# A change to a kernel

A Trainium2 kernel in raw Bass. Each change is traced through the code before it is run; then its result is given, and at the end why.

## The inputs

From the reference program:

~~~python
kernel_name = 'mk_gnn_resnorm_d4_gnn_r32_a93b61'
~~~

The reference program's inputs, by name, type and shape:

~~~text
x: float32 [3125, 256]
src: int32 [50000]
dst: int32 [50000]
edge_attr_50: float32 [50000, 50]
edge_type_2: int32 [50000]
edge_weight: float32 [50000]
L1_gnn_query: float32 [64, 256]
L1_gnn_gate_w1: float32 [512, 256]
L1_gnn_gate_b1: float32 [256]
L1_gnn_gate_w2: float32 [256, 256]
L1_gnn_gate_b2: float32 [256]
L1_gnn_W1: float32 [2, 768, 512]
L1_gnn_q1: float32 [512, 4]
L1_gnn_k1: float32 [512, 4]
L1_gnn_b1: float32 [512]
L1_gnn_W2: float32 [2, 512, 512]
L1_gnn_q2: float32 [512, 4]
L1_gnn_k2: float32 [512, 4]
L1_gnn_b2: float32 [512]
L1_gnn_W3: float32 [2, 512, 128]
L1_gnn_q3: float32 [128, 1]
L1_gnn_k3: float32 [128, 1]
L1_gnn_b3: float32 [128]
L1_gnn_proj_w: float32 [128, 256]
L1_gnn_proj_b: float32 [256]
L2_gnn_aw_W: float32 [256, 256]
L2_gnn_aw_b: float32 [256]
L2_gnn_m1_W: float32 [50, 256]
L2_gnn_m1_b: float32 [256]
L2_gnn_m2_W: float32 [256, 256]
L2_gnn_m2_b: float32 [256]
L2_gnn_o1_W: float32 [256, 256]
L2_gnn_o1_b: float32 [256]
L2_gnn_o2_W: float32 [256, 256]
L2_gnn_o2_b: float32 [256]
L3_gnn_W: float32 [256, 256]
L3_gnn_b: float32 [256]
~~~

## The kernel

This version passes the check below. Parts that the changes do not touch are left out, as marked.

~~~python
from contextlib import ExitStack
import numpy as np
import concourse.bass as bass
from concourse import mybir
F32 = mybir.dt.float32
I32 = mybir.dt.int32
ALU = mybir.AluOpType
ACT = mybir.ActivationFunctionType
AX = mybir.AxisListType
N, E, D = 3125, 50000, 256
P = 125
NT, ET = N // P, E // P
# ... lines 13 to 15 left out
R = 2 * K
KH = R // 2
# ... lines 18 to 28 left out
KS = -(-STEPS // U) * U
NODE_SHIFT = 0.5 / P - 0.5
T = 12
# ... lines 32 to 35 left out
ROUND = 12582912.0
PI_SAFE = 3.1415925
BIG = 1.0e30
def host_constants():
# ... lines 40 to 50 left out
    part, heads = np.arange(H4), np.zeros((H4, 8 + T), np.float32)
# ... lines 52 to 70 left out
    def sem(self, name):
        self.sems.append(self.nc.alloc_semaphore(f"{self.phase}_{name}"))
        return self.sems[-1]
EP, EF = 125, 400
SUBS = 4
WIN = 8
NF = 4
BATCH, NBATCH = 25, 5
SPLIT = 13
def layer0_list(nc, mem, dr, col, turns, wk):
# ... lines 81 to 87 left out
    carry, fresh, rank, place, chunk = (mem.sb(n, [EP, EF]) for n in ("carry", "fresh", "rank", "place", "chunk"))
# ... lines 89 to 95 left out
    NTB = BATCH * SUBS
    inchunk = mem.sb("inchunk", [T100, NTB, WIN])
    picked = [mem.sb(f"picked{q}", [T100, NTB, 64]) for q in range(2)]
    valued = [mem.sb(f"valued{q}", [T100, NTB, WIN, NF]) for q in range(2)]
# ... lines 100 to 106 left out
    psk = mem.ps("k")
    later = [score_buffers(mem, 2, wk[0], 4, psk[:, 0:256]), score_buffers(mem, 3, wk[1], 1, psk[:, 256:512])]
    weights_in, scores, scores_kept = mem.sem("weights_in"), mem.sem("scores"), mem.sem("scores_kept")
# ... lines 110 to 113 left out
    vec = nc.vector
# ... lines 115 to 120 left out
    with nc.Block() as block:
        @block.sync
        def _(sp):
            for t, name in ((raw["src"], "src"), (raw["dst"], "dst"), (th, "edge_weight")):
                sp.dma_start(t[:], dr[name].rearrange("(p f) -> p f", p=EP)).then_inc(landed, 16)
            for t, name in ((ident, "c_ident"), (tri, "c_tri"), (iota, "c_iota")):
                sp.dma_start(t[:], dr[name]).then_inc(landed, 16)
            for n, sc in zip((2, 3), later):
                score_load(nc, sp, sc, dr[f"W{n}_t"], dr[f"L1_gnn_k{n}"], dr[f"L1_gnn_q{n}"], weights_in)
            sp.wait_ge(rho_copied, 2)
            sp.dma_start(dr["rho"].rearrange("(a p) r -> p a r", p=100), rh[:]).then_inc(stored, 16)
            sp.wait_ge(stored, 16)
        @block.vector
        def _(dve):
# ... lines 135 to 240 left out
            def gather(b):
                for h in range(2):
# ... lines 243 to 250 left out
                    for r in range(n):
                        here = flat[:, bass.ds(starts[r], WIN * NF)]
# ... lines 253 to 283 left out
        def _(act):
            act.wait_ge(angles, 1)
            nc.scalar.activation(sn[:], y1[:], ACT.Sin).then_inc(sines, 1)
            nc.scalar.activation(cs[:], y2[:], ACT.Sin).then_inc(sines, 1)
            act.wait_ge(scores, 1)
            for sc in later:
                n = sc["blocks"] * 2 * 2 * sc["heads"]
                nc.scalar.copy(sc["wk"][:].rearrange("p b r s -> p (b r s)"), sc["psk"][:, 0:n]).then_inc(scores_kept, 1)
            act.wait_ge(scores_kept, 2)
            for n in range(6):
                act.wait_ge(turned, n + 1)
                nc.scalar.copy(tp[:, n, :].rearrange("e (p s) -> e s p", s=SUBS),
                               pst[n % 2][0:T100, 0:SUBS * EP].rearrange("e (s p) -> e s p", s=SUBS)).then_inc(copied, 1)
            for n in range(2):
                act.wait_ge(rho_turned, n + 1)
                nc.scalar.copy(rh[:, 4 * n:4 * n + 4, :].rearrange("p a r -> p (a r)"), pst[n][0:100, :]).then_inc(rho_copied, 1)
        @block.tensor
        def _(pe):
# ... lines 302 to 311 left out
            last.then_inc(scores, 1)
# ... lines 313 to 339 left out
def layer0_turn(nc, mem, dr, col, turns, mt):
# ... lines 341 to 365 left out
    vec = nc.vector
    W2 = G // 2 * KH
    blocks = (slice(0, KH), slice(KH, R))
    def flat(ap):
        return ap.rearrange("p n r -> p (n r)")
    with nc.Block() as block:
# ... lines 372 to 397 left out
        def _(dve):
# ... lines 399 to 428 left out
            def grow_x(k, q, lv, h):
                dve.wait_ge(sems["z_made"], k * (2 * (LV - 1)) + 2 * lv - 1 + h)
                here = xc[q][:, h].rearrange("p o n r -> p (o n r)")
                vec.tensor_tensor(here, psz[h][:, 0:2 * W2], here, ALU.add).then_inc(sems["x_grown"], 1)
# ... lines 433 to 495 left out
        def _(act):
# ... lines 497 to 500 left out
            def copy_y(k, n, q):
                rows = blocks[1] if n == LV - 1 else slice(0, R)
                for h in range(2):
                    act.wait_ge(sems["y_made"], k * (2 * LV) + 2 * n + h + 1)
                    to = xc[q][rows, h, 0] if n == 0 else ysb[rows, h]
                    nc.scalar.copy(flat(to), psy[h][rows, 0:W2]).then_inc(sems["y_copied"], 1)
            def fill(k, q):
                act.wait_ge(sems["x_grown"], k * (2 * (LV - 2)) + 2 * LV - 2)
                for b in blocks:
                    nc.scalar.copy(full[b, :, b].rearrange("p (h n) r -> p h n r", h=2), xc[q][b, :, 0]).then_inc(sems["full_made"], 1)
                for h in range(2):
                    act.wait_ge(sems["z_made"], k * (2 * (LV - 1)) + 2 * (LV - 1) - 1 + h)
                    nc.scalar.copy(full[blocks[1], 2 * h:2 * h + 2, blocks[0]],
                                   psz[h][blocks[1], 0:W2].rearrange("p (n r) -> p n r", r=KH)).then_inc(sems["full_made"], 1)
            def copy_r(k, c):
                act.wait_ge(sems["r_made"], k * G + c + 1)
                nc.scalar.copy(rs[:], psr[:, 0:D]).then_inc(sems["r_copied"], 1)
# ... lines 518 to 630 left out
    k["place"], k["value"] = mem.sb("k_place", [P, ET], I32), mem.sb("k_value", [P, ET, 2], I32)
# ... lines 632 to 637 left out
def edge_order(nc, mem, dr, keep):
# ... lines 639 to 659 left out
    cont, single, both = mem.sb("cont", [4, KS + 1]), mem.sb("single", [4, KS]), mem.sb("both", [4, 2, KS])
    heads = mem.sb("heads2", [H4, 8 + T])
# ... lines 662 to 671 left out
    vec = nc.vector
    def tiles(name):
        return dr[name].rearrange("(c p l) -> p c l", p=EC, l=P)
    with nc.Block() as block:
        @block.sync
        def _(sp):
            for n, t in list(ints.items()) + [("edge_weight", ew)]:
                sp.dma_start(t[:], tiles(n)).then_inc(landed, 16)
            sp.dma_start(ident[:], dr["c_ident"]).then_inc(landed, 16)
            sp.dma_start(tri[:], dr["c_tri"]).then_inc(landed, 16)
            sp.dma_start(iota[:], dr["c_iota"]).then_inc(landed, 16)
            sp.dma_start(column[:], dr["c_column"]).then_inc(landed, 16)
            sp.dma_start(heads[:], dr["c_heads"]).then_inc(landed, 16)
            sp.wait_ge(floats, 1)
            with nc.allow_non_contiguous_dma(reason="one word per edge tile"):
                sp.dma_start(dr["ends"].rearrange("(c p) -> p c", p=EC), f["dst"][:, :, P - 1]).then_inc(stored, 16)
            sp.wait_ge(stored, 16)
            sp.dma_start(lasts[:], dr["ends"].partition_broadcast(P)).then_inc(back, 16)
            sp.wait_ge(blank, 1)
            for name, w in (("qe", 8), ("qe1", 2)):
                sp.dma_start(dr[name][0:E, :].rearrange("(p r) s -> p (r s)", p=P), zeros[:, 0:E // P * w]).then_inc(stored, 16)
            for r in range(3):
                sp.wait_ge(masked, r + 1)
                sp.dma_start(dr["masks"][r * NR:(r + 1) * NR].rearrange("s p c -> p s c"), mrow[:]).then_inc(mask_out, 16)
            sp.wait_ge(mask_out, 48)
            sp.wait_ge(stored, 48)
        @block.gpsimd
        def _(pool):
            pool.wait_ge(found, 1)
            for t in range(NT):
                nc.gpsimd.indirect_dma_start(
                    out=near_i[:, t, :], out_offset=None, in_=dr["dst"].rearrange("(e l) -> e l", l=P),
                    in_offset=bass.IndirectOffsetOnAxis(ap=tile_i[:, t:t + 1], axis=0)).then_inc(near_in, 16)
        @block.vector
        def _(dve):
# ... lines 707 to 714 left out
            vec.tensor_scalar(node[:], iota[0:P, 0:NT], float(P), column[0:P, 0:1], ALU.mult, ALU.add)
# ... lines 716 to 723 left out
            for b in range(0, NT, NB):
# ... lines 725 to 727 left out
                vec.tensor_reduce(tile_of[:, b:b + NB], less[:], AX.X, ALU.add)
                dve.drain()
            vec.tensor_scalar(clamped[:], tile_of[:], float(ET - 1), None, ALU.min)
# ... lines 731 to 735 left out
            vec.scalar_tensor_tensor(row[:], f["edge_type_2"][:], float(N), f["src"][:], ALU.mult, ALU.add)
            vec.tensor_scalar(d1[:], fd[:], 1.0, None, ALU.add)
            vec.tensor_scalar(lo[:], fd[:, :, 0], 1.0 / P, NODE_SHIFT, ALU.mult, ALU.add)
            vec.tensor_scalar(hi[:], fd[:, :, P - 1], 1.0 / P, NODE_SHIFT, ALU.mult, ALU.add)
            dve.drain()
            vec.tensor_scalar(lo[:], lo[:], ROUND, -ROUND, ALU.add, ALU.add)
            vec.tensor_scalar(hi[:], hi[:], ROUND, -ROUND, ALU.add, ALU.add)
# ... lines 743 to 753 left out
            vec.tensor_scalar(tmp[:], tmp[:], ROUND, None, ALU.add)
            dve.drain()
            vec.tensor_scalar(tmp[:], tmp[:], -ROUND, None, ALU.add)
            vec.tensor_scalar(ew[:], ew[:], float(np.float32(np.pi / 10.0)), float(np.pi / 2), ALU.mult, ALU.add)
# ... lines 758 to 771 left out
            for c in range(NEC):
                vec.tensor_scalar(at_or_past[:, c], iota[0:EC, 0:KS], start[:, c:c + 1], None, ALU.is_ge)
                vec.tensor_scalar(gapb[:, c], one[:, c], gap[:, c:c + 1], None, ALU.mult)
                vec.tensor_scalar(eid[:, c], one[:, c], column[0:EC, 0:1], float(EC * c - 1), ALU.add, ALU.add)
# ... lines 776 to 783 left out
            for n, dst in enumerate((nk, valid, steps, None, None, keep["cut"], None)):
# ... lines 785 to 788 left out
                elif n == 1:
# ... lines 790 to 792 left out
                    vec.tensor_scalar(valid[:], valid[:], float(1 - NT), float(NT - 1), ALU.mult, ALU.add)
# ... lines 794 to 800 left out
                    vec.tensor_scalar(apart[:], apart[:], float(NT), float(NT), ALU.mult, ALU.min)
                    dve.drain()
                    vec.tensor_tensor(keep["part"][:], apart[:], ends_of[:, :, :, 0], ALU.max)
                elif n == 2:
                    vec.scalar_tensor_tensor(steps[:], nk[:], -float(P), ps, ALU.mult, ALU.add).then_inc(taken, 1)
                    dve.drain()
                    vec.tensor_scalar(keep["dloc"][:, 0:KS], steps[:], -1.0, None, ALU.add)
                    vec.tensor_scalar(spread[:], steps[:].rearrange("p (s t) -> p s t", t=T).unsqueeze(2).broadcast_to(
# ... lines 809 to 825 left out
            for sums, op in ((lower, ALU.is_lt), (equal, ALU.is_equal)):
                for b in range(0, NT, NB):
# ... lines 828 to 830 left out
                    vec.tensor_reduce(sums[:, b:b + NB], less[:, :, 0:P], AX.X, ALU.add)
                    dve.drain()
            vec.scalar_tensor_tensor(lower[:], tile_of[:], float(P), lower[:], ALU.mult, ALU.add)
            vec.tensor_scalar(equal[:], equal[:], 0.0, None, ALU.is_gt)
            vec.tensor_scalar(node[:], node[:], float(E), None, ALU.add)
# ... lines 836 to 863 left out
            for r in range(3):
# ... lines 865 to 867 left out
                for at, edge in ((P + 1, 0), (2 * P + 1, P - 1)):
                    vec.tensor_tensor(differ[:], dl, dl[:, :, edge:edge + 1].broadcast_to([H4, NR, P]), ALU.not_equal)
# ... lines 870 to 876 left out
                vec.tensor_tensor(differ[:], iota[0:H4, 0:P].unsqueeze(1).broadcast_to([H4, NR, P]),
                                  dl[:, :, 0:1].broadcast_to([H4, NR, P]), ALU.is_equal)
                dve.drain()
                vec.tensor_scalar(mrow[:, :, 3 * P + 1:MW], differ[:], heads[:, 8:9], None, ALU.mult)
# ... lines 881 to 883 left out
        def _(act):
            act.wait_ge(cosine, 1)
            nc.scalar.activation(cut[:], ew[:], ACT.Sin).then_inc(cosine, 1)
# ... lines 887 to 921 left out
def gate_weights(mem):
    return dict(pr=projection_buffers(mem, 6, 512, 4), gw1=mem.sb("gw1", [128, 4, D]), gw2=mem.sb("gw2", [128, 2, D]),
                gb1=mem.sb("gb1", [128, 2]), gb2=mem.sb("gb2", [128, 2]), gc=mem.sb("gc", [128, 2]),
                qc=mem.sb("qc", [128, 2]), qb=mem.sb("qb", [128, 2, P]), xb=mem.sb("xb", [P, 2, 512]),
                kb=mem.sb("kb", [P, 2, 8]))
def source_order(nc, mem, dr, keep, gate):
    src, tile, lane = mem.sb("src", [P, ET]), mem.sb("tile", [P, ET]), mem.sb("lane", [P, ET])
    hot, running = mem.sb("hot", [P, NT, ET]), mem.sb("running", [P, NT, ET])
    before, count, base = mem.sb("before", [P, NT]), mem.sb("count", [P, NT]), mem.sb("base", [P, NT])
    place, step = mem.sb("place", [P, ET]), mem.sb("step", [P, ET])
    need, wide, ends = mem.sb("need", [NT, 1]), mem.sb("wide", [NT, P]), mem.sb("ends", [NT, 1])
    past = mem.sb("past", [NT, KS])
    blank = mem.sb("blank", [P, KS, 2], I32)
    iota, tri, ones = mem.sb("iota", [128, 512]), mem.sb("tri", [128, 128]), mem.sb("ones", [P, P])
    ps_lanes, ps_total, ps_first, ps_end, ps_step = (mem.ps(n) for n in ("lanes", "total", "first", "end", "step"))
    landed, blanked, cleared, counted, totals, spread, started, passed, listed = (mem.sem(n) for n in (
        "landed", "blanked", "cleared", "counted", "totals", "spread", "begun", "passed", "listed"))
# ... lines 939 to 944 stand in the diff
        @block.sync
        def _(sp):
            sp.dma_start(iota[:], dr["c_iota"]).then_inc(landed, 16)
            sp.dma_start(tri[:], dr["c_tri"]).then_inc(landed, 16)
            with nc.allow_non_contiguous_dma(reason="short vectors"):
                sp.dma_start(gate["qc"][:], dr["L1_gnn_query"][0].rearrange("(b p) -> p b", p=128)).then_inc(weights_in, 16)
                sp.dma_start(gate["gb1"][:], dr["L1_gnn_gate_b1"].rearrange("(b p) -> p b", p=128)).then_inc(weights_in, 16)
                sp.dma_start(gate["gb2"][:], dr["L1_gnn_gate_b2"].rearrange("(b p) -> p b", p=128)).then_inc(weights_in, 16)
            sp.dma_start(gate["gw1"][:], dr["L1_gnn_gate_w1"].rearrange("(b p) o -> p b o", p=128)).then_inc(weights_in, 16)
            sp.dma_start(gate["gw2"][:], dr["L1_gnn_gate_w2"].rearrange("(b p) o -> p b o", p=128)).then_inc(weights_in, 16)
            projection_load(nc, sp, pr, dr["L1_gnn_W1"], dr["W1_t"], dr["L1_gnn_k1"], dr["L1_gnn_q1"], weights_in)
            sp.wait_ge(blanked, 1)
            sp.dma_start(dr["grouped"].rearrange("(p s) c -> p (s c)", p=P), blank[:].rearrange("p s c -> p (s c)")).then_inc(
                cleared, 16)
            sp.wait_ge(cleared, 16)
            sp.wait_ge(weights_in, 16 * LOADS)
        @block.tensor
        def _(pe):
# ... lines 963 to 972 left out
            for o in range(2):
                for b in range(2):
                    last = mm(pr["psk"][:, 128 + o:129 + o], gate["gw1"][:, 2 + b, 128 * o:128 * o + 128], gate["qc"][:, b:b + 1],
                              start=(b == 0), stop=(b == 1))
            last.then_inc(gate_c, 1)
            pe.wait_ge(query_rows, 1)
            for r in range(2):
                for b in range(2):
                    mm(pr["psx"][r][0:P, :], gate["qb"][:, b, :], pr["w"][:, 2 + b, r, :], start=(b == 0), stop=(b == 1))
            score_weights(nc, pr).then_inc(scores, 1)
            pe.wait_ge(scaled, 1)
            for r in range(2):
                for b in range(2):
                    last = mm(pr["psk"][0:P, 256 + 8 * r:264 + 8 * r], gate["qb"][:, b, :], pr["wk"][:, 2 + b, r, :],
                              start=(b == 0), stop=(b == 1))
            last.then_inc(bias_made, 1)
        @block.vector
        def _(dve):
# ... lines 991 to 998 left out
            vec.tensor_scalar(tile[:], src[:], 1.0 / P, NODE_SHIFT, ALU.mult, ALU.add)
            vec.tensor_copy(keep["value"][:, :, 0], keep["dst_tile"][:])
            dve.drain()
            vec.tensor_scalar(tile[:], tile[:], ROUND, -ROUND, ALU.add, ALU.add)
            dve.wait_ge(landed, 32)
            dve.drain()
            vec.tensor_tensor(hot[:], tile[:].unsqueeze(1).broadcast_to([P, NT, ET]),
                              iota[0:P, 0:NT].unsqueeze(2).broadcast_to([P, NT, ET]), ALU.is_equal)
            vec.scalar_tensor_tensor(lane[:], tile[:], -float(P), src[:], ALU.mult, ALU.add)
            dve.drain()
            flat = hot[:].rearrange("p b t -> p (b t)")
            vec.tensor_tensor_scan(running[:].rearrange("p b t -> p (b t)"), flat, flat, 0.0, ALU.add, ALU.max)
            vec.tensor_copy(keep["value"][:, :, 1], lane[:])
            dve.drain()
            vec.tensor_copy(before[:, 1:NT], running[:, 0:NT - 1, ET - 1])
            dve.drain()
            vec.tensor_tensor(count[:], running[:, :, ET - 1], before[:], ALU.subtract)
# ... lines 1016 to 1020 left out
            vec.tensor_scalar(need[:], need[:], ROUND, -ROUND, ALU.add, ALU.add)
            dve.drain()
            vec.tensor_scalar(wide[:], ones[0:NT, 0:P], need[:, 0:1], None, ALU.mult)
            dve.drain()
            dve.nop().then_inc(spread, 1)
            dve.wait_ge(started, 1)
            vec.tensor_tensor(ends[:], ps_end[0:NT, 0:1], need[:], ALU.add)
            vec.tensor_scalar(base[:], ps_first[0:P, 0:NT], float(P), -1.0, ALU.mult, ALU.add)
            dve.drain()
            vec.tensor_scalar(past[:], iota[0:NT, 0:KS], ends[:, 0:1], None, ALU.is_ge)
            vec.tensor_tensor(base[:], base[:], before[:], ALU.subtract)
            dve.drain()
            dve.nop().then_inc(passed, 1)
            dve.wait_ge(weights_in, 16 * LOADS)
            for b in range(2):
                vec.tensor_scalar(gate["qb"][:, b, :], wide_ones[:], gate["qc"][:, b:b + 1], None, ALU.mult)
            dve.drain()
# ... lines 1038 to 1072 stand in the diff
            out=dr["grouped"], out_offset=bass.IndirectOffsetOnAxis(ap=keep["place"][:, t:t + 1], axis=0),
            in_=keep["value"][:, t, :], in_offset=None).then_inc(sem, 16)
def put_queries(nc, qe, keep, t, qsb, sem):
    nc.gpsimd.indirect_dma_start(
        out=qe, out_offset=bass.IndirectOffsetOnAxis(ap=keep["q_row"][:, t:t + 1], axis=0),
        in_=qsb[:, t].rearrange("p r h -> p (r h)"), in_offset=None).then_inc(sem, 16)
def node_tiles(nc, keep, first, count):
    _, tiles = nc.values_load_multi_w_load_instructions(
        keep["nk"][0:1, bass.ds(first, count)], engines=(mybir.EngineType.DVE,), min_val=0, max_val=NT - 1,
        skip_runtime_bounds_check_because="node tiles of steps are made on chip within 0 and NT - 1")
    return tiles
def part_tiles(nc, keep, s, engine):
    parts = T // HF
    _, values = nc.values_load_multi_w_load_instructions(
        keep["part"][:].rearrange("o s p -> o (s p)")[:, bass.ds(s * parts, parts)], engines=(engine,), min_val=0, max_val=NT,
        skip_runtime_bounds_check_because="parts are made on chip as tile numbers below NT, or NT")
    return values
def attention(nc, mem, dr, keep, agg, heads, width, layer, coming):
    H, W = heads, width // heads
    F, HT, PART = H * (W + 1), heads * T, P * 2 * heads
# ... lines 1093 to 1110 left out
    hot = mem.sb("hot", [H4, 8 + T])
    ones, zero = mem.sb("ones4", [4, 1]), mem.sb("zero", [P, 1])
    sc, al = mem.sb("sc", [P, H, T]), mem.sb("al", [P, H, T])
    both, dw = mem.sb("both", [HT, 2 * P]), mem.sb("dw", [HT, P + 1])
# ... lines 1115 to 1133 left out
    vec, mm = nc.vector, nc.tensor.matmul
    PARTS = T // HF
    coming_in = nm("coming_in")
    with nc.Block() as block:
        @block.gpsimd
        def _(pool):
            for c in range(NEC):
                nc.gpsimd.indirect_dma_start(
                    out=first[:, c].rearrange("p r h -> p (r h)"), out_offset=None, in_=q_table,
                    in_offset=bass.IndirectOffsetOnAxis(ap=keep["first"][:, c:c + 1], axis=0)).then_inc(first_in, 16)
            for step in range(STEPS):
                q, j = step // T % 3, step % T
                if step >= 3 * T and step % HF == 0:
                    pool.wait_ge(summed, step - 2 * T + HF)
                nc.gpsimd.indirect_dma_start(
                    out=gx[:, q, j, :], out_offset=None, in_=table, in_offset=bass.IndirectOffsetOnAxis(
                        ap=keep["row_step"][:, step:step + 1], axis=0)).then_inc(x_in[q], 16)
        @block.sync
        def _(sp):
# ... lines 1153 to 1157 left out
            sp.dma_start(hot[:], dr["c_heads"]).then_inc(landed, 16)
# ... lines 1159 to 1194 left out
        def _(act):
# ... lines 1196 to 1198 left out
            def scale(s, q):
                act.wait_ge(weights_made, s + 1)
                for j in range(T):
                    for h in range(H - 1 if j < shared * HF else H):
                        here = gx[:, q, j, h * (W + 1):(h + 1) * (W + 1)]
                        last = nc.scalar.activation(here, here, ACT.Copy, scale=wt[q][:, h, j:j + 1])
                    last.then_inc(acted, 1)
            act.wait_ge(blank, 1)
            for h in range(H):
                act.wait_ge(q_summed, h + 1)
                nc.scalar.copy(qs[:, :, h], psw[h % 2][0:P, 0:KS]).then_inc(q_taken, 1)
            nc.scalar.activation(agg[:, 0:spread_tiles, 0:F], zero[:].unsqueeze(2).broadcast_to([P, spread_tiles, F]),
# ... lines 1211 to 1221 left out
        def _(pe):
# ... lines 1223 to 1227 left out
            def list_ends(s):
                pe.wait_ge(ends_made, s + 1)
                pe.nop().then_inc(held, 1)
                for n in range(2):
                    last = mm(psc[0:H, n * T:n * T + T], lhs[:, n, :], hot[0:HT, 8:8 + T], start=True, stop=True)
# ... lines 1233 to 1248 left out
            def sums(s, q, p, together):
                n = s * T + p * HF
                for j in range(HF):
# ... lines 1252 to 1259 left out
                    for half in range(banks):
                        at = p * HF + j
                        last = mm(psa[b][0:P, half, 0:BF], sel[:, 0, p, j, :], gx[:, q, at, half * BF:(half + 1) * BF],
# ... lines 1263 to 1305 left out
        def _(dve):
# ... lines 1307 to 1340 left out
            def spread_in_tiles(s, q, landings):
# ... lines 1342 to 1347 left out
                vec.tensor_tensor(lhs[:], hot[0:HT, 0:H].unsqueeze(1).broadcast_to([HT, 2, H]),
                                  both[:, P - 1:P + 1].unsqueeze(2).broadcast_to([HT, 2, H]), ALU.mult).then_inc(ends_made, 1)
            def spread_over_tiles(s):
                here = bass.ds(s * T, T)
                dve.wait_ge(ends_listed, s + 1)
                vec.tensor_tensor_scan(state_f[:, bass.ds(s * T + 1, T)], keep["ntile"][0:H, 0, here], psc[0:H, 0:T],
                                       state_f[:, bass.ds(s * T, 1)], ALU.add, ALU.max)
                vec.tensor_tensor_scan(state_b[:, T - 1::-1], keep["ntile"][0:H, 1, here],
# ... lines 1356 to 1360 left out
                vec.tensor_tensor(wide[:], carry[:].unsqueeze(2).broadcast_to([H, 2, H, T]),
                                  ident[0:H, 0:H].unsqueeze(1).unsqueeze(3).broadcast_to([H, 2, H, T]), ALU.mult).then_inc(
# ... lines 1363 to 1389 left out
            def last_head(s, q, p, loads=False):
                tiles = None
                if p < shared:
                    here = gx[:, q, p * HF:p * HF + HF, (H - 1) * (W + 1):F]
# ... lines 1394 to 1405 left out
            def add(n, b, tile, steps):
                dve.wait_ge(summed, n + steps + T)
                here = agg[:, bass.ds(tile, 1), 0:F].rearrange("p o (b f) -> p (o b) f", b=banks)
                vec.tensor_tensor(here, psa[b][0:P, :, 0:BF], here, ALU.add).then_inc(added, steps)
                dve.drain()
            def grow_and_add(n, tile, steps):
                dve.wait_ge(summed, n + steps + T)
                here = agg[:, bass.ds(tile, 1), 0:F].rearrange("p o f -> p (o f)")
# ... lines 1414 to 1471 left out
def rows(ap, t, base=0):
# ... lines 1473 to 1478 left out
    vec = nc.vector
# ... lines 1480 to 1489 left out
    vec = nc.vector
# ... lines 1491 to 1494 left out
def projection_buffers(mem, blocks, width, heads):
    outs = width // 128
    return dict(blocks=blocks, width=width, heads=heads, outs=outs,
                w=mem.sb("w", [128, blocks, 2, width]), wt=mem.sb("wt", [128, outs, 2, blocks * 128]),
                qk=mem.sb("qk", [128, outs, 2, heads]), wk=mem.sb("wk", [128, blocks, 2, 2 * heads]),
                psx=[mem.ps(f"x{r}") for r in range(2)], psk=mem.ps("k"))
def score_buffers(mem, n, wk, heads, psk):
    outs = {4: 4, 1: 1}[heads]
    return dict(blocks=4, heads=heads, outs=outs, wk=wk, psk=psk, wt=mem.sb(f"wt{n}", [128, outs, 2, 512]),
                qk=mem.sb(f"qk{n}", [128, outs, 2, heads]))
# ... lines 1505 to 1518 left out
def score_weights(nc, pr):
    heads, outs = pr["heads"], pr["outs"]
# ... lines 1521 to 1524 left out
                last = nc.tensor.matmul(pr["psk"][:, at:at + 2 * heads], pr["wt"][:, o, r, b * 128:b * 128 + 128],
                                        pr["qk"][:, o].rearrange("p s h -> p (s h)"), start=(o == 0),
                                        stop=(o == outs - 1))
    return last
def take_score_weights(nc, pr):
    n = pr["blocks"] * 2 * 2 * pr["heads"]
    return nc.vector.tensor_copy(pr["wk"][:].rearrange("p b r s -> p (b r s)"), pr["psk"][:, 0:n])
def table_row(pr, xsb, r):
    H, W = pr["heads"], pr["width"] // pr["heads"]
# ... lines 1534 to 1537 left out
def nodes_gate(nc, mem, dr, keep, mt, gate):
    LAST, GN, RING = len(GROUPS) - 1, 4, 3
    pr, gw1, gw2, gc, gb2, xb, kb = (gate[n] for n in ("pr", "gw1", "gw2", "gc", "gb2", "xb", "kb"))
    psx = [pr["psx"], [mem.ps(f"x{r}b") for r in range(2)]]
# ... lines 1542 to 1558 left out
    vec, mm = nc.vector, nc.tensor.matmul
# ... lines 1560 to 1565 left out
    with nc.Block() as block:
# ... lines 1567 to 1616 left out
        def _(pool):
            nc.gpsimd.memset(power[:], -0.5).then_inc(powered, 1)
            pool.wait_ge(powered, 1)
            def root(g):
                pool.wait_ge(var_made, g + 1)
                nc.gpsimd.tensor_tensor(rsd[:, tiles(g)], var[:, tiles(g)], power[:, 0:len(GROUPS[g])], ALU.pow).then_inc(
                    rsd_made, 1)
            root(0)
            root(1)
            for g in range(LAST + 1):
                for j, t in enumerate(GROUPS[g]):
                    if j == min(2, len(GROUPS[g]) - 1) and g + 2 <= LAST:
                        root(g + 2)
                    group_edges(nc, pool, dr, keep, range(6 * t, 6 * t + 6), grouped)
                    pool.wait_ge(taken, t + 1)
                    put_queries(nc, dr["qe"], keep, t, qsb, put)
            pool.wait_ge(grouped, 16 * 6 * NT)
            pool.wait_ge(put, 16 * NT)
        @block.tensor
        def _(pe):
# ... lines 1637 to 1677 left out
            def table(t):
# ... lines 1679 to 1682 left out
                blocks = [(x0t[:, g % 2, 0, at:at + P], 0), (x0t[:, g % 2, 1, at:at + P], 1), (x1t[:, g % 2, 0, at:at + P], 4),
# ... lines 1684 to 1713 left out
        def _(act):
            def take_x1(g):
# ... lines 1716 to 1719 left out
                nc.scalar.copy(x1t[:, g % 2, :, 0:n], psg[:, :, 0:n]).then_inc(x1t_made, 1)
# ... lines 1721 to 1726 left out
            def gate(g):
# ... lines 1728 to 1734 left out
            def take_x0(g):
# ... lines 1736 to 1739 left out
                nc.scalar.copy(x0[:, 0:n].rearrange("p t c -> p (t c)"), psg[0:P].rearrange("p b c -> p (b c)")[:, 0:n * D]).then_inc(
# ... lines 1741 to 1747 left out
        def _(dve):
            def residual(k):
# ... lines 1750 to 1752 left out
                here = slice(some.start, some.stop)
                vec.tensor_tensor(xn[:, here], psy[0:P, 0:len(some), :], xn[:, here], ALU.add).then_inc(y_taken, 1)
# ... lines 1755 to 1768 left out
            def gate(g):
# ... lines 1770 to 1775 left out
            def take(t):
# ... lines 1777 to 1782 left out
                scores = pr["psk"][0:P, 0:16].rearrange("p (r s) -> p r s", r=2)
# ... lines 1784 to 1813 left out
def nodes_attend(nc, mem, dr, keep, agg, bias, w, wk, width, heads, first):
    F, H = width, heads
    FW, RING, RAW, AHEAD = F + H, 3, 4, 3
    pr = dict(w=w, wk=wk, heads=H, width=F, psx=[mem.ps(f"x{r}") for r in range(2)], psk=mem.ps("k"))
    psx = [pr["psx"], [mem.ps(f"x{r}b") for r in range(2)]]
    psk, pst = [pr["psk"], mem.ps("kb")], [mem.ps(f"t{q}") for q in range(2)]
# ... lines 1820 to 1831 left out
    vec, mm = nc.vector, nc.tensor.matmul
    xw = (dr["xw"] if H == 4 else dr["xw1"]).rearrange("(r n) c -> n r c", r=2)
    SCATTERS, BEFORE = (3, 6 * NT) if first else (2, 9 * NT)
    with nc.Block() as block:
# ... lines 1836 to 1858 left out
        def _(pool):
            for t in range(NT):
                group_edges(nc, pool, dr, keep, range(BEFORE + SCATTERS * t, BEFORE + SCATTERS * (t + 1)), grouped)
                pool.wait_ge(taken, t + 1)
                put_queries(nc, dr["qe" if H == 4 else "qe1"], keep, t, qsb, put)
            pool.wait_ge(grouped, 16 * SCATTERS * NT)
            pool.wait_ge(put, 16 * NT)
# ... lines 1866 to 1901 left out
        def _(act):
# ... lines 1903 to 1908 left out
            def take_rest(t):
                if H == 4:
# ... lines 1911 to 1913 left out
                    nc.scalar.copy(table_row(pr, xsb[:, t % RING], 1)[:, :, 0:F // H], heads_of(pr, psx[t % 2][1][0:P, 0:F])).then_inc(
# ... lines 1915 to 1940 left out
        def _(dve):
            def attend(t):
                here = agg[:, t, 0:4 * 129].rearrange("p (h c) -> p h c", c=129)
# ... lines 1944 to 1959 left out
            def take(t):
# ... lines 1961 to 1967 left out
                scores = psk[t % 2][0:P, 0:4 * H].rearrange("p (r s) -> p r s", r=2)
# ... lines 1969 to 1995 left out
def nodes_mix(nc, mem, dr, keep, agg, weights):
# ... lines 1997 to 2003 left out
    xa, xb = mem.sb("xa", [P, NT, D]), mem.sb("xb", [P, NT, D])
# ... lines 2005 to 2014 left out
    vec, mm = nc.vector, nc.tensor.matmul
# ... lines 2016 to 2019 left out
    with nc.Block() as block:
        @block.sync
        def _(sp):
            for g in range(LAST + 1):
                if g:
                    sp.wait_ge(x_in, 32 * g)
                sp.dma_start(xa[:, tiles(g)], by_node("x0", g)).then_inc(x_in, 16)
                sp.dma_start(xb[:, tiles(g)], by_node("x1", g)).then_inc(x_in, 16)
            for g in range(LAST + 1):
                sp.wait_ge(x2_made, g + 1)
                sp.dma_start(by_node("x2", g), xa[:, tiles(g)]).then_inc(x2_out, 16)
                sp.wait_ge(h2_made, g + 1)
                sp.dma_start(by_node("h2", g), hsb[:, g % 2, 0:len(GROUPS[g])]).then_inc(h2_out[g % 2], 16)
            sp.wait_ge(x2_out, 16 * (LAST + 1))
            sp.wait_ge(h2_out[0], 16 * (LAST // 2 + 1))
            sp.wait_ge(h2_out[1], 16 * ((LAST + 1) // 2))
        @block.gpsimd
        def _(pool):
            nc.gpsimd.memset(power[:], -0.5).then_inc(powered, 1)
            pool.wait_ge(powered, 1)
            def root(out, x, g, made, done):
                n = len(GROUPS[g])
                pool.wait_ge(made, g + 1)
                nc.gpsimd.tensor_tensor(out[:, tiles(g)], x[:, tiles(g)], power[:, 0:n], ALU.pow).then_inc(done, 1)
            at = iter(range(11 * NT, 14 * NT))
            for n in range(6):
                group_edges(nc, pool, dr, keep, (next(at),), grouped)
            for g in range(LAST + 1):
                root(inv, ssm, g, squared, inv_made)
                for n in range(4):
                    group_edges(nc, pool, dr, keep, (next(at),), grouped)
                root(rsd, var, g, var_made, rsd_made)
                for n in range(4):
                    group_edges(nc, pool, dr, keep, (next(at),), grouped)
            group_edges(nc, pool, dr, keep, at, grouped)
            pool.wait_ge(grouped, 16 * 3 * NT)
# ... lines 2056 to 2107 left out
        def _(act):
            def take_turned(g):
                n = len(GROUPS[g]) * P
                act.wait_ge(turned, g + 1)
                if g >= 2:
                    act.wait_ge(o_made, g - 1)
                nc.scalar.activation(ht[:, g % 2, 0:n], pst[:, 0:n], ACT.Relu).then_inc(ht_made, 1)
            def take_table(g):
                n = len(GROUPS[g])
                act.wait_ge(x2_turned, g + 1)
                if g:
                    act.wait_ge(table, g)
                nc.scalar.copy(x2t[:, :, 0:n * P], psu[:, :, 0:n * P]).then_inc(x2t_made, 1)
            take_turned(0)
            take_turned(1)
            for g in range(LAST + 2):
                if g + 1 < LAST:
                    take_turned(g + 2)
                if g:
                    take_table(g - 1)
        @block.vector
        def _(dve):
# ... lines 2130 to 2145 left out
            def take_table(g):
# ... lines 2147 to 2150 left out
                vec.tensor_tensor(hsb[:, g % 2, 0:n], psh[0:P, 0:n, :], ab[:].unsqueeze(1).broadcast_to([P, n, D]), ALU.add).then_inc(
# ... lines 2152 to 2198 left out
    _, values = nc.values_load_multi_w_load_instructions(
        keep["part"][:].rearrange("o s p -> o (s p)")[:, bass.ds(first, count)], engines=(engine,), min_val=0, max_val=NT,
        skip_runtime_bounds_check_because="parts are made on chip as tile numbers below NT, or NT")
# ... lines 2202 to 2213 left out
def filter_sum(nc, mem, dr, keep, agg, coming):
# ... lines 2215 to 2221 left out
    half = mem.sb("half", [128, 1])
# ... lines 2223 to 2231 left out
    e_in, hot_in = ([mem.sem(f"{n}{q}") for q in range(2)] for n in ("e", "hot"))
    coming_in = mem.sem("coming_in")
    vec, mm = nc.vector, nc.tensor.matmul
# ... lines 2235 to 2244 left out
    with nc.Block() as block:
        @block.gpsimd
        def _(pool):
            for step in range(STEPS):
                j, n = step % HF, step // HF
                if j == 0 and n >= LAP:
                    pool.wait_ge(ms_made, n - LAP + 1)
                nc.gpsimd.indirect_dma_start(
                    out=gx[:, n % LAP, j, :], out_offset=None, in_=dr["h2"], in_offset=bass.IndirectOffsetOnAxis(
                        ap=keep["src_step"][:, step:step + 1], axis=0)).then_inc(x_in[n % LAP], 16)
# ... lines 2255 to 2336 left out
        def _(act):
            def log(parts):
# ... lines 2339 to 2344 left out
                for x, lg, made in parts[::-1]:
                    nc.scalar.activation(lg[:], lg[:], ACT.Ln, scale=0.5, bias=half[0:lg.shape[0], :]).then_inc(made, 1)
# ... lines 2347 to 2362 left out
        def _(dve):
# ... lines 2364 to 2370 left out
            def make_f2(i, r):
                if runs(i, r):
                    dve.wait_ge(filt, i * LAP + r + 1)
                    vec.tensor_tensor(f2[r % 2][:], ps2[0:P], mb[:].unsqueeze(1).broadcast_to([P, HF, D]), ALU.add).then_inc(
# ... lines 2375 to 2382 left out
            def add(i, r, tile):
                def one(to, j):
                    here = agg[:, bass.ds(to, 1), 0:D].rearrange("p o f -> p (o f)")
# ... lines 2386 to 2419 left out
def nodes_filter(nc, mem, dr, keep, agg, weights):
# ... lines 2421 to 2424 left out
    half = mem.sb("half", [128, 1])
# ... lines 2426 to 2436 left out
    vec, mm = nc.vector, nc.tensor.matmul
# ... lines 2438 to 2441 left out
    with nc.Block() as block:
        @block.sync
        def _(sp):
            for g in range(LAST + 1):
                if g:
                    sp.wait_ge(x_in, 16 * g)
                sp.dma_start(xr[:, tiles(g)], by_node("x2", g)).then_inc(x_in, 16)
            for g in range(LAST + 1):
                sp.wait_ge(x3_made, g + 1)
                sp.dma_start(by_node("x3", g), xr[:, tiles(g)]).then_inc(x3_out, 16)
                sp.wait_ge(h3_made, g + 1)
                sp.dma_start(by_node("h3", g), hs[:, g % 2, 0:len(GROUPS[g])]).then_inc(h3_out[g % 2], 16)
            sp.wait_ge(x3_out, 16 * (LAST + 1))
            sp.wait_ge(h3_out[0], 16 * (LAST // 2 + 1))
            sp.wait_ge(h3_out[1], 16 * ((LAST + 1) // 2))
        @block.gpsimd
        def _(pool):
            nc.gpsimd.memset(power[:], -0.5).then_inc(powered, 1)
            pool.wait_ge(powered, 1)
            group_edges(nc, pool, dr, keep, range(14 * NT, 14 * NT + 8), grouped)
            for g in range(LAST + 1):
                pool.wait_ge(var_made, g + 1)
                nc.gpsimd.tensor_tensor(rsd[:, tiles(g)], var[:, tiles(g)], power[:, 0:len(GROUPS[g])], ALU.pow).then_inc(
                    rsd_made, 1)
                group_edges(nc, pool, dr, keep, range(14 * NT + 8 + 6 * g, 14 * NT + 14 + 6 * g), grouped)
            pool.wait_ge(grouped, 16 * 50)
# ... lines 2468 to 2527 left out
        def _(act):
            nc.scalar.preload_act_table_set("natural_log_exp_and_others")
            act.wait_ge(blank, 1)
            def take_turned(g):
# ... lines 2532 to 2535 left out
                nc.scalar.copy(at[:, :, 0:n], psa[:, :, 0:n]).then_inc(at_made, 1)
            def log(g):
# ... lines 2538 to 2543 left out
                nc.scalar.activation(lg[:, :, 0:n], lg[:, :, 0:n], ACT.Ln, scale=0.5, bias=half[:]).then_inc(log_made, 1)
            def take_rows(g):
# ... lines 2546 to 2549 left out
                nc.scalar.copy(x3t[:, :, 0:n], psa[:, :, 0:n]).then_inc(x3t_made, 1)
# ... lines 2551 to 2561 left out
        def _(dve):
# ... lines 2563 to 2601 left out
            def take_table(g):
# ... lines 2603 to 2606 left out
                vec.tensor_tensor(hs[:, g % 2, 0:n, 0:D], psh[0:P, 0:n, :], b3[:].unsqueeze(1).broadcast_to([P, n, D]), ALU.add).then_inc(
# ... lines 2608 to 2622 left out
def source_mean(nc, mem, dr, keep, agg):
    W, RING = D + 1, 4
# ... lines 2625 to 2637 left out
    vec = nc.vector
# ... lines 2639 to 2641 left out
    with nc.Block() as block:
        @block.sync
        def _(sp):
            sp.dma_start(grouped[:].rearrange("p s c -> p (s c)"), dr["grouped"].rearrange("(p s) c -> p (s c)", p=P)).then_inc(
                listed, 16)
            sp.dma_start(iota[:], dr["c_iota"]).then_inc(landed, 16)
            sp.dma_start(x3[:], by_node("x3")).then_inc(x3_in, 16)
            for g in range(NT // GROUP):
                sp.wait_ge(made, g + 1)
                tiles = slice(g * GROUP, (g + 1) * GROUP)
                sp.dma_start(by_node("out")[:, tiles], res[:, tiles]).then_inc(done, 16)
            sp.wait_ge(done, 16 * (NT // GROUP))
        @block.gpsimd
        def _(pool):
            pool.wait_ge(listed, 16)
            for step in range(STEPS):
                h, j = step // HF, step % HF
                if h >= RING and j == 0:
                    pool.wait_ge(summed, (h - RING + 2) * HF)
                nc.gpsimd.indirect_dma_start(
                    out=gx[:, h % RING, j, :], out_offset=None, in_=dr["h3"], in_offset=bass.IndirectOffsetOnAxis(
                        ap=grouped[:, step, 0:1], axis=0)).then_inc(x_in[h % RING], 16)
        @block.tensor
        def _(pe):
            pe.nop().then_inc(summed, HF)
            def sums(h, i, q):
                pe.wait_ge(sel_made, h + 1)
                pe.wait_ge(added, h + 1)
                pe.wait_ge(x_in[q], i * (16 * HF) + 16 * HF)
                for j in range(HF):
                    nc.tensor.matmul(pss[q % 2][0:P, j, 0:W], sel[:, q % 2, j, :], gx[:, q, j, :], start=True,
                                     stop=True).then_inc(summed, 1)
            with pe.Fori(0, TURNS) as i:
                for q in range(RING):
                    sums(i * RING + q, i, q)
            for q in range(LEFT):
                sums(TURNS * RING + q, TURNS, q)
        @block.scalar
        def _(act):
            act.wait_ge(var_made, 1)
            nc.scalar.activation(root[:], root[:], ACT.Sqrt).then_inc(root_made, 1)
        @block.vector
        def _(dve):
# ... lines 2685 to 2688 left out
            def add(h, q):
# ... lines 2690 to 2692 left out
                for j in range(HF):
                    dve.wait_ge(summed, h * HF + (HF + j + 1))
                    here = agg[:, bass.ds(tiles[j], 1), 0:W].rearrange("p o f -> p (o f)")
# ... lines 2696 to 2737 left out
def build(nc, dr):
# ... lines 2739 to 2747 left out
    with phase("keep") as keeper:
        mt = keeper.sb("mt", [128, 2, D])
        wk = [keeper.sb(f"wk{n}", [128, 4, 2, 2 * heads]) for n, heads in ((2, 4), (3, 1))]
# ... lines 2751 to 2757 left out
        keep = edge_lists(keeper)
# ... lines 2759 to 2762 left out
        with phase("weights") as held:
            gate = gate_weights(held)
# ... lines 2765 to 2769 left out
        for n, width, heads in ((1, 512, 4), (2, 128, 1)):
# ... lines 2771 to 2812 left out
~~~

## The check

Each version is built for the chip and then run in the instruction-level simulator with its race detector on. The run must end, and the outputs must be finite and agree with the reference within bounds. A version can fail by a data race, a semaphore race, a deadlock, NaN or inf, wrong values, a read of memory that it has not written, or a refusal by the build. The simulator fills memory that was never written with NaN and refuses most reads of bytes that still belong to an earlier tile.

## Change 1, to the kernel above

~~~diff
--- before.py
+++ after.py
@@ -939,6 +939,8 @@
     weights_in, gate_c, scores, query_rows, scaled, bias_made = (mem.sem(n) for n in (
         "weights_in", "gate_c", "scores", "query_rows", "scaled", "bias_made"))
     wide_ones = mem.sb("wide_ones", [128, P])
+    scores_kept, based, valued = mem.sem("scores_kept"), mem.sem("based"), mem.sem("valued")
+    DV = 16
     vec, mm, pr = nc.vector, nc.tensor.matmul, gate["pr"]
     LOADS = PROJECTION_LOADS + 5
     with nc.Block() as block:
@@ -1038,35 +1040,59 @@
             dve.nop().then_inc(query_rows, 1)
             vec.tensor_tensor(base[:], ps_lanes[0:P, 0:NT], base[:], ALU.add)
             dve.drain()
-            vec.tensor_tensor(running[:], running[:], base[:].unsqueeze(2).broadcast_to([P, NT, ET]), ALU.add)
-            dve.drain()
-            vec.tensor_tensor(running[:], running[:], hot[:], ALU.mult)
+            dve.nop().then_inc(based, 1)
+            here = running[:, 0:DV, :]
+            vec.tensor_tensor(here, here, base[:, 0:DV].unsqueeze(2).broadcast_to([P, DV, ET]), ALU.add)
+            dve.drain()
+            vec.tensor_tensor(here, here, hot[:, 0:DV, :], ALU.mult)
+            dve.wait_ge(valued, 1)
             dve.wait_ge(listed, 1)
             vec.tensor_scalar(keep["bucket"][:], ps_step[0:1, 0:KS], float(NT - 1), None, ALU.min)
-            dve.wait_ge(gate_c, 1)
+            dve.drain()
+            left = NT
+            while left > 2:
+                half = left // 2
+                vec.tensor_tensor(running[:, 0:half, :], running[:, 0:half, :], running[:, left - half:left, :], ALU.add)
+                dve.drain()
+                left -= half
+            vec.tensor_tensor(place[:], running[:, 0, :], running[:, 1, :], ALU.add)
+            dve.drain()
+            vec.tensor_scalar(step[:], place[:], 1.0 / P, NODE_SHIFT, ALU.mult, ALU.add)
+            dve.drain()
+            vec.tensor_scalar(step[:], step[:], ROUND, -ROUND, ALU.add, ALU.add)
+            dve.drain()
+            vec.scalar_tensor_tensor(place[:], step[:], -float(P), place[:], ALU.mult, ALU.add)
+            dve.drain()
+            vec.scalar_tensor_tensor(keep["place"][:], place[:], float(KS), step[:], ALU.mult, ALU.add)
             dve.wait_ge(scores, 1)
             vec.tensor_tensor(gate["gc"][:], pr["psk"][:, 128:130], gate["gb1"][:], ALU.add)
-            take_score_weights(nc, pr)
-            dve.drain()
+            dve.drain()
+        @block.gpsimd
+        def _(pool):
+            pool.wait_ge(based, 1)
+            here = running[:, DV:NT, :]
+            nc.gpsimd.tensor_tensor(here, here, base[:, DV:NT].unsqueeze(2).broadcast_to([P, NT - DV, ET]), ALU.add)
+            pool.drain()
+            nc.gpsimd.tensor_tensor(here, here, hot[:, DV:NT, :], ALU.mult).then_inc(valued, 1)
+        @block.scalar
+        def _(act):
+            act.wait_ge(scores, 1)
+            n = pr["blocks"] * 2 * 2 * pr["heads"]
+            nc.scalar.copy(pr["wk"][:].rearrange("p b r s -> p (b r s)"), pr["psk"][:, 0:n]).then_inc(scores_kept, 1)
+            act.wait_ge(query_rows, 1)
+            act.wait_ge(scores_kept, 1)
             for b in range(2):
-                vec.tensor_scalar(pr["w"][:, 4 + b], pr["w"][:, 4 + b], gate["qc"][:, b:b + 1], None, ALU.mult)
-                vec.tensor_scalar(pr["wk"][:, 4 + b], pr["wk"][:, 4 + b], gate["qc"][:, b:b + 1], None, ALU.mult)
-            dve.drain()
-            dve.nop().then_inc(scaled, 1)
-            vec.tensor_reduce(place[:], running[:].rearrange("p b t -> p t b"), AX.X, ALU.add)
-            dve.drain()
-            vec.tensor_scalar(step[:], place[:], 1.0 / P, NODE_SHIFT, ALU.mult, ALU.add)
-            dve.drain()
-            vec.tensor_scalar(step[:], step[:], ROUND, -ROUND, ALU.add, ALU.add)
-            dve.drain()
-            vec.scalar_tensor_tensor(place[:], step[:], -float(P), place[:], ALU.mult, ALU.add)
-            dve.drain()
-            vec.scalar_tensor_tensor(keep["place"][:], place[:], float(KS), step[:], ALU.mult, ALU.add)
-            dve.wait_ge(bias_made, 1)
+                for r in range(2):
+                    nc.scalar.mul(pr["w"][:, 4 + b, r], pr["w"][:, 4 + b, r], gate["qc"][:, b:b + 1])
+                last = nc.scalar.mul(pr["wk"][:, 4 + b].rearrange("p r s -> p (r s)"), pr["wk"][:, 4 + b].rearrange("p r s -> p (r s)"),
+                                     gate["qc"][:, b:b + 1])
+            act.drain()
+            act.nop().then_inc(scaled, 1)
             for r in range(2):
-                vec.tensor_copy(gate["xb"][:, r, :], pr["psx"][r][0:P, :])
-            vec.tensor_copy(gate["kb"][:].rearrange("p r s -> p (r s)"), pr["psk"][0:P, 256:272])
-            dve.drain()
+                nc.scalar.copy(gate["xb"][:, r, :], pr["psx"][r][0:P, :])
+            act.wait_ge(bias_made, 1)
+            nc.scalar.copy(gate["kb"][:].rearrange("p r s -> p (r s)"), pr["psk"][0:P, 256:272])
+            act.drain()
 def group_edges(nc, pool, dr, keep, tiles, sem):
     for t in tiles:
         nc.gpsimd.indirect_dma_start(
~~~

### Trace

1. The diff, hunk by hunk.
 - Hunk 1: semaphores `scores_kept`, `based`, `valued`; `DV = 16`.
 - Hunk 2, vector: `dve.nop().then_inc(based, 1)`. The add of `base` and product with `hot` cover `running[:, 0:16, :]`. A wait on `valued` follows, then a halving sum replaces the `tensor_reduce`. `place`, `step` and `keep["place"]` move up. The `gate_c` wait goes, and `gc` is made last.
 - Hunk 2, new gpsimd body: the add and product for `running[:, 16:25, :]`.
 - Hunk 2, new scalar body: copies `psk[:, 0:n]` into `wk`, scales `w` and `wk` blocks 4 and 5, signals `scaled`, and copies `xb` and `kb`. The vector lines for these go, with their `bias_made` wait.

2. Shapes. N=3125 and P=125 give NT=25; E=50000 gives ET=400. The vector engine takes planes 0..15 and gpsimd takes 16..24, 9 planes. `base[:, DV:NT]` has 9 columns, matching `[P, NT - DV, ET]`. The two parts of `running` are disjoint, and both engines only read `hot` and `base`.

3. Does gpsimd see finished data? `base` is written by `vec.tensor_tensor(base[:], ps_lanes...)`, then `dve.drain()`, then the nop that raises `based`. The scan into `running` and the comparison into `hot` are drained much earlier on the same queue. `pool.wait_ge(based, 1)` therefore covers all three. Between the two pool instructions stands `pool.drain()`, and each partition is served by the same core in both. All operands are SBUF tensors, so the rule against gpsimd in PSUM is not touched.

4. Does the vector engine read the upper planes too early? `dve.wait_ge(valued, 1)` precedes the halving, and the increment rides on the product itself. The vector product on planes 0..15 is followed by the `bucket` instruction and `dve.drain()` before the first halving add. Both parts are ordered.

5. The halving by hand.
 - left=25: half=12, planes 0..11 += 13..24, left=13.
 - left=13: half=6, planes 0..5 += 7..12, left=7.
 - left=7: half=3, planes 0..2 += 4..6, left=4.
 - left=4: half=2, planes 0..1 += 2..3, left=2; the loop ends.
 `place` = plane 0 + plane 1. Plane 12 survives the first trip and plane 6 the second, and each is added next time. Outputs and second inputs never overlap, and a drain closes each trip. Each column has one nonzero plane at most, so the changed order of addition leaves the values equal.

6. Place arithmetic: the `step` and `place` lines are the removed ones, each with a drain between. Before the end of the block there is a final `dve.drain()`.

7. Semaphore cycles. The PE waits `query_rows`, raises `scores`, waits `scaled`, raises `bias_made`. ACT waits `scores`, `query_rows`, `scores_kept`, raises `scaled`, then waits `bias_made`. Vector raises `query_rows` before `based` and waits `valued`, `listed`, `scores`. Pool needs only `based`. No circle forms in the printed lines. Each new semaphore has one increment source, so no wait can be met by another.

8. Is the lost `gate_c` wait needed? On the PE, `last.then_inc(gate_c, 1)` precedes `score_weights(nc, pr).then_inc(scores, 1)`, and matmuls complete in program order. The kept `scores` wait covers the `gc` sums.

9. Scalar operands. n = 6·2·2·4 = 96, inside `psk`. `wk` is read by the multiplies after `scores_kept`. `qc` was landed before vector made `qb`, and `query_rows` follows that, so ACT may read it. `w` blocks 4 and 5 are not read by the printed bias matmuls, which use `qb` and `wk` 2 and 3. A per-partition scale operand is legal for ACT. `act.drain()` precedes the nop raising `scaled`. `xb` copies `psx` after `scores`, whose matmuls came earlier on the PE.

10. `kb` waits for `bias_made`, then reads columns 256..271, the two 8-column groups at 256 and 264. The order with the PE holds.

11. The bank of `psk` deserves its own look. Columns 0..95, 128..129 and 256..271 are all below 512 fp32, so they lie in one 2 KiB bank. Three engines now touch it:
 - ACT: `nc.scalar.copy(... pr["psk"][:, 0:n])` after `scores`, and the `kb` read.
 - PE: `mm(pr["psk"][0:P, 256 + 8 * r:...], ...)` after `scaled`.
 - Vector: `vec.tensor_tensor(gate["gc"][:], pr["psk"][:, 128:130], ...)` after `scores`.

12. Does anything order the vector read with the PE write? Formerly the `gc` read and a drain stood before the vector nop that raised `scaled`, and the PE waited for that. Now `scaled` is raised by ACT, which waits only `scores`, `query_rows` and `scores_kept`. Vector raises none of these after reading `gc`, and its `scores` wait is met before the bias matmuls start. So the bias matmuls and the `gc` read are unordered in either direction, in the same bank and quadrants.

13. The same question for ACT against vector: both wait `scores` ≥ 1 and then read the bank, with nothing between them. The Trainium skill's PSUM page says that two engines on one bank and quadrant at once collide, reads against reads included and disjoint columns included, and that colliding readers get wrong data.

14. Does timing close it? Vector first waits for gpsimd's two passes over 3600 elements per partition and then runs the halving, while ACT does a few short copies. The `gc` read is probably late, after the bias matmuls. That is likelihood, not order: no semaphore states it. The columns read and written differ, so a byte-wise check alone would see no overlap; a check by bank would.

15. Forecast. Arithmetic, sums, handovers and waits close. The one open fault is `psk`: the `gc` read lost its place before `scaled`, so a PE write and ACT reads share its bank with nothing between. A PSUM bank conflict is the likelier first failure, with a pass possible if only bytes or actual overlap count.

Verdict before the run: it fails with a data race (chance of passing: 42 in 100).

### Result

The version failed with a data race.

~~~text
PsumBankConflict: PSUM bank conflict (core 0): DVE READ(weights_k_ps) and the earlier PE WRITE(weights_k_ps) both use PSUM bank 2, partitions 0-31, and nothing orders them: the earlier instruction is PE instruction #3640 and engine DVE is only synchronized with PE instructions through #3636.
Prior Instruction I-3803 :  PE Matmult out=[dt.float32@weights_k_ps_set+264:[[512, 125], [1, 8]]] in=[dt.float32@weights_wk_sb_set+56:[[96, 128], [1, 8]], dt.float32@weights_qb_sb_set+125:[[250, 128], [1, 125]]] start_tensor_calc=False stop_tensor_calc=True tile_size=(128, 128) tile_position=(0, 0)  update:S[bucket_bias_made]++1
Current Instruction I-3880 : DVE TensorTensor wait:S[bucket_scores]>=1 out=[dt.float32@weights_gc_sb_set:[[2, 128], [1, 2]]] in=[dt.float32@weights_k_ps_set+128:[[512, 128], [1, 2]], dt.float32@weights_gb1_sb_set:[[2, 128], [1, 2]]] op=AluOpType.add 
~~~

## Trying a fix

Step 12 found this. `DVE READ(weights_k_ps)` at +128 is the `gc` add; `PE WRITE` #3640 at +264 is the last bias matmul, which raises `bias_made`. DVE knows PE only through #3636. A repair must order `gc` against ACT's reads from step 13 too.

~~~diff
--- before.py
+++ after.py
@@ -1065,5 +1065,5 @@
             dve.drain()
             vec.scalar_tensor_tensor(keep["place"][:], place[:], float(KS), step[:], ALU.mult, ALU.add)
-            dve.wait_ge(scores, 1)
+            dve.wait_ge(scores_kept, 2)
             vec.tensor_tensor(gate["gc"][:], pr["psk"][:, 128:130], gate["gb1"][:], ALU.add)
             dve.drain()
@@ -1092,5 +1092,5 @@
                 nc.scalar.copy(gate["xb"][:, r, :], pr["psx"][r][0:P, :])
             act.wait_ge(bias_made, 1)
-            nc.scalar.copy(gate["kb"][:].rearrange("p r s -> p (r s)"), pr["psk"][0:P, 256:272])
+            nc.scalar.copy(gate["kb"][:].rearrange("p r s -> p (r s)"), pr["psk"][0:P, 256:272]).then_inc(scores_kept, 1)
             act.drain()
 def group_edges(nc, pool, dr, keep, tiles, sem):
~~~

The `kb` copy follows `bias_made` and ACT's first `psk` read, and now raises `scores_kept` to 2, which the `gc` read awaits. Thus all PE writes and ACT reads of the bank precede it. The second increment comes after ACT's own wait for 1, so it is safe there. ACT needs nothing from the vector engine after `query_rows`, so no circle forms. What remains is a second fault that this stop hid, in left-out lines; that risk is small. Chance of passing: 90 in 100.

The patched version passed the check.

The pass confirms that the `gc` read now follows the bias matmuls. By the code it also follows ACT's reads of `psk`; the first run reported no ACT pair, and the patched version was not run on a chip. The patch cures the fault and keeps the change's split of work. It gives up the chance to run the `gc` add before the `kb` copy; running beside it was never safe, since both read the same bank and quadrants. No printed line shows another place to mend.

## Why change 1 failed

The rule, on the Trainium skill's PSUM page, goes by bank and quadrant and not by byte: two engines there need an order between them, even at disjoint columns. Before the change the `gc` read and a `dve.drain()` stood before the vector nop that raised `scaled`, and the PE waits for `scaled` before the bias matmuls.

On a chip, accesses that coincide raise an error and return wrong data; whether these two would coincide is not run, and the vector read likely falls well after the matmuls.

The trace in hindsight. The forecast was right. Step 12 decided it, and steps 11 and 13 supplied the shared bank and the rule; all three hold.

The result settles the doubt of steps 14 and 15, whether bytes or banks count: the checker goes by bank and by order. The message calls the PE write earlier, which agrees with a late read, but it gives no times.

The pair of step 13, ACT's reads against the vector read, was not reported. The patched version orders it as well, because the vector engine waits for ACT's `kb` copy, the last of ACT's reads of `psk` there.

To carry over. When work moves to another engine together with the semaphore it raises, list every PSUM read or write that the old engine made before that raise and still makes, and check that each is still ordered against the PE writes and the new engine's accesses to the same bank and quadrants, disjoint columns included.
